# A change to a kernel

A Trainium2 kernel in raw Bass. Each change is traced through the code before it is run; then its result is given, and at the end why.

## The inputs

From the reference program:

~~~python
kernel_name = 'mk_xattn_ffn_d1_seqx_r4_ed9e60'
~~~

The reference program's inputs, by name, type and shape:

~~~text
x: float32 [2, 1024, 256]
ctx_1024: float32 [2, 154, 256]
L0_xattn_Wq: float32 [16, 256, 16]
L0_xattn_bq: float32 [16, 16]
L0_xattn_Wk: float32 [16, 256, 16]
L0_xattn_bk: float32 [16, 16]
L0_xattn_Wv: float32 [16, 256, 16]
L0_xattn_bv: float32 [16, 16]
L0_xattn_Wo: float32 [256, 256]
L0_xattn_bo: float32 [256]
L0_ffn_router_w: float32 [8, 256]
L0_ffn_w1: float32 [8, 1024, 256]
L0_ffn_w2: float32 [8, 256, 1024]
~~~

## The kernel

This version passes the check below. Parts that the changes do not touch are left out, as marked.

~~~python
import math
import numpy as np
import concourse.bass as bass
from concourse import mybir
from contextlib import ExitStack, nullcontext
B, S, D = 2, 1024, 256
KEYS = 154
HEADS, DK = 16, 16
E, HID = 8, 1024
TOK = B * S
P = 128
TILES = TOK // P
# ... lines 13 to 15 left out
GROUPS = HEADS // GH
QUADS = HEADS // 4
PAIRED = HEADS // 2
MACROS = TILES // 2
RING = 4
PAIR = 2 * P
PAIRS = (2 * TOK + E * (PAIR - 1)) // PAIR
SLOTS = 2 * PAIRS
ROW = D + 2
PICKS = 2 * TILES
# ... lines 26 to 30 left out
def xattn_moe_kernel(nc, x, ctxT, wq, bq, wk, bk, wv, bv, wo, bo, rwT, wexp,
                     ident, headmask, before, em8, count, tilecode, lane, out):
    fp32, f32r = mybir.dt.float32, mybir.dt.float32r
    bf16, fp16, i32 = mybir.dt.bfloat16, mybir.dt.float16, mybir.dt.int32
    ALU, ACT, AX = mybir.AluOpType, mybir.ActivationFunctionType, mybir.AxisListType
    rows = nc.dram_tensor("rows", [TOK + P, ROW], fp32).ap()
    qd = nc.dram_tensor("qd", [RING, 2, 32, PAIRED, PAIR], fp32).ap()
    md = nc.dram_tensor("md", [RING, 4 * PAIRED, PAIR], fp32).ap()
    with ExitStack() as ctx:
        def sb(name, shape, dt=fp32):
            return ctx.enter_context(nc.sbuf_tensor(name, shape, dt))
        def sem(name):
            return ctx.enter_context(nc.semaphore(name))
        id_sb = sb("id_sb", [P, P])
        mask_sb = sb("mask_sb", [P, GH])
        before_sb = sb("before_sb", [P, P])
        before_bf = sb("before_bf", [P, P], bf16)
        ones_bf = sb("ones_bf", [P, P], bf16)
        em8_sb = sb("em8_sb", [P, E])
        count_sb = sb("count_sb", [P, P])
        tilecode_sb = sb("tilecode_sb", [P, PICKS])
        lane_sb = sb("lane_sb", [P, 1])
# ... lines 53 to 61 left out
        XS = sb("XS", [P, TILES * D])
        xs = XS[:, :].rearrange("p (t d) -> p t d", t=TILES)
        LG = sb("LG", [P, TILES, E])
        HT = 2 * HJ * PAIR
        KBW = 2 * W1 + 4 * W2 + HT
        KB = sb("KB", [P, KBW], f32r)
        ws1 = KB[:, 0:2 * W1].rearrange("p (s w) -> p s w", s=2)
# ... lines 69 to 73 left out
        KS = kb_part(0, (B, PAIRED, 2 * KEYS), "b p k", b=B, p=PAIRED)
# ... lines 75 to 78 left out
        VP = sb("VP", [P, (B + 2) * 768 + 5 * 4 * P])
# ... lines 80 to 84 left out
        wraw1 = VP[:, 0:2 * W1].rearrange("p (e w) -> p e w", e=2)
# ... lines 86 to 94 left out
        KT = big[:, o2:o2 + GROUPS * B * KEYS].rearrange("p (g n) -> p g n", g=GROUPS)
# ... lines 96 to 111 left out
        OT = sb("OT", [P, GROUPS, PAIR])
        x1 = sb("x1", [P, 2, 2, D])
        st2 = sb("st2", [P, 2, 2, 6])
        mv2 = sb("mv2", [P, 2, 2, 4])
        xn2 = sb("xn2", [P, 2, 2, D])
# ... lines 117 to 147 stand in the diff
        tok_i = sb("tok_i", [P, SLOTS], i32)
# ... lines 149 to 154 stand in the diff
        t_split = sb("t_split", [1, PAIRS], i32)
        XG = big[:, WB:WB + 4 * ROW].rearrange("p (u c) -> p u c", u=4)
        xgT = sb("xgT", [P, 2, 2, KC, PAIR], f32r)
        wrow = sb("wrow", [P, 4, 2, 4])
        gtok = sb("gtok", [P, 4], i32)
# ... lines 160 to 168 left out
        ps_s = [ctx.enter_context(nc.psum_tensor(f"ps_s{u}", [P, 2, 512], fp32)) for u in range(2)]
# ... lines 170 to 175 stand in the diff
            return ps_a if m == 2 else ps_c
        ps_v = [ps_t[1], ps_t[0]]
        ld_k, ld_v, ld_q, ld_w, ld_c, ld_xa, ld_xb, ld_x0, ld_x1 = (sem(n) for n in
            ("ld_k", "ld_v", "ld_q", "ld_w", "ld_c", "ld_xa", "ld_xb", "ld_x0", "ld_x1"))
        zero_made, zero_stored, wts_made, wts_stored = (sem(n) for n in ("zero_made", "zero_stored", "wts_made", "wts_stored"))
        const_made, v_zeroed, kr_zeroed = (sem(n) for n in ("const_made", "v_zeroed", "kr_zeroed"))
# ... lines 182 to 198 left out
        bT_psum, rec_made, heads_made, hT_psum, OT_made = (sem(n) for n in
            ("bT_psum", "rec_made", "heads_made", "hT_psum", "OT_made"))
        xb_made, wo_psum, x1_made = sem("xb_made"), sem("wo_psum"), sem("x1_made")
        x1_stored = [sem(f"x1_stored{u}") for u in range(2)]
        xr_stored = [sem(f"xr_stored{u}") for u in range(2)]
# ... lines 204 to 212 stand in the diff
        xgT_psum, xgT_made, gtok_made, wr1, wrow_made = (sem(n) for n in
            ("xgT_psum", "xgT_made", "gtok_made", "wr1", "wrow_made"))
        up_psum, hid_made, hidT_lo, xgT_hi = (sem(n) for n in
            ("up_psum", "hid_made", "hidT_lo", "xgT_hi"))
        down_psum, low_made, ys_made, added = sem("down_psum"), sem("low_made"), sem("ys_made"), sem("added")
        dve_passed, pool_passed = sem("dve_passed"), sem("pool_passed")
        block = ctx.enter_context(nc.Block())
        def steps(step, last_steps=None):
            for m in range(0, MACROS if last_steps else MACROS + 2):
                step(m, lambda d: 0 <= m + d < MACROS)
            if last_steps:
                last_steps()
        def by_memory(m):
            return m // RING + int(m % RING > 0)
        LAST = MACROS - 1
        def value_bank(m, n):
            return (ps_s[n][:, 0, :] if m == LAST else (ps_a, ps_c)[n][:, :]).rearrange("p (q n) -> p q n", q=2)
        def tiles_of(t, m):
            return t[2 * m * P:(2 * m + 2) * P, :].rearrange("(i p) d -> p i d", p=P)
        PARTS1 = [slice(k * HID + h * (HID // 2), k * HID + (h + 1) * (HID // 2)) for h in range(2) for k in range(KC)]
        NP1 = len(PARTS1)
# ... lines 234 to 247 left out
        def table(t, s):
            return t[0:1, s:s + 1] if isinstance(s, int) else t[0:1, bass.ds(s, 1)]
# ... lines 250 to 257 left out
        def _(sp):
            sp.dma_start(ctx_sb, ctxT.rearrange("(c p) n -> p c n", p=P)).then_inc(ld_k, 16)
            sp.dma_start(wk_sb, wk.rearrange("(c p) n -> p c n", p=P)).then_inc(ld_k, 16)
            sp.dma_start(bk_sb[:, :], bk.rearrange("(g p) -> p g", p=P),
                         allow_slow_non_contiguous=True).then_inc(ld_k, 16)
# ... lines 263 to 273 left out
            def queries(m):
                u = m % RING
                if by_memory(m) > 1:
                    sp.wait_ge(qs_loaded[u], 32 * (by_memory(m) - 1))
                sp.wait_ge(q_lo_made, m + 1)
                for r in range(4):
                    sp.dma_start(qd[u, :, :, 2 * r:2 * r + 2, :].rearrange("s l g n -> l s g n"),
                                 Q2[32 * r:32 * r + 32, m % 2, :, :, :]).then_inc(qd_stored[u], 16)
            def maxima(m):
                u = m % RING
                if m >= RING:
# ... lines 285 to 306 stand in the diff
                if e:
                    sp.wait_ge(w1_loaded, 16 * e)
                sp.dma_start(wraw1[:, e % 2, :], wexp[e, :, 0:W1]).then_inc(w1_loaded, 16)
                if e >= 2:
                    sp.wait_ge(w2_lo, e - 1)
# ... lines 312 to 321 stand in the diff
            for e in range(2, E):
                load_expert(e)
        @block.gpsimd
        def _(pool):
            pool.memset(ones_bf[:, :], 1.0).then_inc(const_made, 1)
# ... lines 327 to 335 left out
            def wait_alone(s, n):
                pool.wait_ge(s, n)
                if not isinstance(n, int):
                    pool.sem_inc(pool_passed, 1)
# ... lines 340 to 397 left out
            def middle_keys(b):
                pool.wait_ge(km_hi, 2 * b + 2)
                for r in range(4):
                    if r:
                        pool.wait_ge(ks_mid, 4 * b + r)
# ... lines 403 to 408 stand in the diff
            rstd(0, mv1, var1_made, rstd1_made)
# ... lines 410 to 421 left out
            def step(m, has):
# ... lines 423 to 438 left out
                    low_queries(m + 4)
# ... lines 440 to 454 stand in the diff
                                        bass.IndirectOffsetOnAxis(gtok[:, n:n + 1], 0)).then_inc(xg_loaded[u % 2], 16)
# ... lines 456 to 470 stand in the diff
            for h in range(2):
# ... lines 472 to 491 left out
        def _(act):
# ... lines 493 to 595 left out
            def last_heads(i):
# ... lines 597 to 603 stand in the diff
                if i == 0:
# ... lines 605 to 612 stand in the diff
                    last_heads(i)
                for i in range(2):
                    last_xn2T(i)
            def step(m, has):
# ... lines 617 to 646 left out
                            high_keys(1, (j - 1) // 2)
# ... lines 648 to 657 stand in the diff
                act.wait_ge(w1_loaded, 16 * e + 16)
                for cols in PARTS1[2 * h:2 * h + 2]:
                    act.activation(ws1[:, 0, cols], raw(wraw1, e, cols), ACT.Copy).then_inc(w1_hi, 1)
            def split_w2(e, par):
                act.wait_ge(w2_loaded, 16 * e + 16)
                dst = ws2[:, par, 0, :] if isinstance(par, int) else ws2[:, bass.ds(par, 1), 0, :].squeeze(1)
# ... lines 664 to 669 stand in the diff
                for b in banks:
# ... lines 671 to 675 left out
                    act.activation(hid[:, b, :], ps_s[b // 2][:, b % 2, :], ACT.Gelu).then_inc(hid_made, 1)
            def scale_low(s, u, h):
                act.wait_ge(down_psum, 2 * s + h + 1)
                act.wait_ge(wrow_made, s + 1)
                if not isinstance(s, int) or s >= 1:
# ... lines 681 to 688 stand in the diff
            to_split = act.value_load(table(t_split, 0), min_val=0, max_val=E * E - 1)
# ... lines 690 to 709 left out
        def _(dve):
            def wait_alone(s, n):
                dve.wait_ge(s, n)
                if not isinstance(n, int):
                    dve.sem_inc(dve_passed, 1)
# ... lines 715 to 790 left out
            def maxima(m, n):
                i, k = n // 4, n % 4
                dve.wait_ge(s_psum, 8 * m + n + 1)
                dve.tensor_reduce(mx[:, i, :, 2 * k:2 * k + 2].rearrange("p a b -> p b a"),
                                  ps_s[n % 2][:, :, 0:2 * KEYS].rearrange("p b (h k) -> p b h k", h=2),
                                  AX.X, ALU.max).then_inc(mx_made, 1)
# ... lines 797 to 806 left out
            def normalise(m, i):
                dve.wait_ge(bT_psum, 2 * m + i + 1)
                turned = (ps_a, ps_c)[i][:, :].rearrange("p (h c) -> p h c", h=HEADS)
                dve.reciprocal(rec[:, i, :], turned[:, :, DK]).then_inc(rec_made, 1)
                dve.wait_ge(rec_made, 2 * m + i + 1)
                if m >= 1:
                    dve.wait_ge(hT_psum, m)
                dve.tensor_tensor(heads[:, i, :, :], turned[:, :, 0:DK],
                                  rec[:, i, :].unsqueeze(2).to_broadcast([P, HEADS, DK]), ALU.mult).then_inc(heads_made, 1)
            def add_residual(m, i):
                u = m % 2
                dve.wait_ge(wo_psum, 2 * m + i + 1)
                dve.wait_ge(xb_made, m + 1)
                if m >= 2:
                    dve.wait_ge(x1_stored[u], 16 * (m // 2))
                    dve.wait_ge(xn2_made, 2 * (m - 1))
                dve.tensor_tensor(x1[:, u, i, :], (ps_a, ps_c)[i][:, 0:D], xs[:, 2 * m + i, :], ALU.add).then_inc(x1_made, 1)
# ... lines 824 to 850 left out
            def last_statistics(i):
                u = LAST % 2
                dve.wait_ge(x1_made, 2 * LAST + i + 1)
                dve.bn_stats(st2[:, u, i, :], x1[:, u, i, :]).then_inc(st2_made, 1)
                dve.wait_ge(st2_made, 2 * LAST + i + 1)
                dve.bn_aggr(mv2[:, u, i, 0:2], st2[:, u, i, :]).then_inc(mv2_made, 1)
                dve.wait_ge(mv2_made, 2 * LAST + i + 1)
                dve.tensor_scalar(mv2[:, u, i, 2:3], mv2[:, u, i, 1:2], EPS, None, ALU.add).then_inc(var2_made, 1)
            def last_norm(i):
                u = LAST % 2
                dve.wait_ge(rstd2_made, LAST + i + 1)
                if i == 0:
                    dve.wait_ge(xn2_made, 2 * LAST)
                    dve.wait_ge(xr_stored[u], 16 * (LAST // 2))
# ... lines 865 to 885 stand in the diff
                        maxima(m + 2, n)
                if has(-2):
                    dve.wait_ge(lg_psum, m - 1)
                    dve.tensor_copy(LG[:, 2 * (m - 2):2 * (m - 2) + 2, :],
                                    ps_t[0][:, 0:2 * E].rearrange("p (i e) -> p i e", i=2)).then_inc(lg_made, 1)
# ... lines 891 to 896 stand in the diff
                    if has(2):
                        maxima(m + 2, n)
# ... lines 899 to 909 left out
                if has(-1):
# ... lines 911 to 934 stand in the diff
                                       r_st[0:1, :].unsqueeze(1).to_broadcast(wide), ALU.is_ge))
                then(dve.tensor_reduce(t_e[:, :], t_cmp[:, :, :], AX.X, ALU.add))
                then(dve.scalar_tensor_tensor(t_sum[:, :], t_e[:, 1:PAIRS + 1], float(E), t_e[:, 0:PAIRS],
# ... lines 938 to 940 left out
                then(dve.tensor_tensor(t_sum[:, :], t_e[:, 1:PAIRS + 1], t_e[:, 0:PAIRS], ALU.subtract))
                then(dve.scalar_tensor_tensor(t_new[:, 1:PAIRS + 1], t_e[:, 1:PAIRS + 1], -1.0, t_sum[:, :],
# ... lines 943 to 995 stand in the diff
                for n in range(2 * h, 2 * h + 2):
                    cols = PARTS1[n]
                    dve.wait_ge(w1_hi, NP1 * e + n + 1)
                    dve.tensor_tensor(ws1[:, 1, cols], raw(wraw1, e, cols), ws1[:, 0, cols].bitcast(fp32),
                                      ALU.subtract).then_inc(w1_lo, 1)
            def split_w2(e, par):
                dve.wait_ge(w2_hi, e + 1)
# ... lines 1003 to 1020 stand in the diff
                dve.wait_ge(xgT_psum, s + 1)
# ... lines 1022 to 1039 left out
            def low_part(s, u, banks):
                for b in banks:
                    js = slice(2 * b, 2 * b + 2)
                    dve.wait_ge(hid_made, 4 * s + b + 1)
# ... lines 1044 to 1049 stand in the diff
                low_part(0, 0, (2 * h, 2 * h + 1))
                with dve.If(to_split > 0):
# ... lines 1052 to 1077 left out
        def _(pe):
# ... lines 1079 to 1227 left out
            def router(m):
                pe.wait_ge(xn2T_made, m + 1)
                for i in range(2):
                    for c in range(KC):
# ... lines 1232 to 1237 stand in the diff
            q_product(0)
# ... lines 1239 to 1262 left out
            for n in range(5, 8):
# ... lines 1264 to 1269 stand in the diff
                xn2_transposes(LAST - 1)
                router(LAST - 1)
# ... lines 1272 to 1278 stand in the diff
                    wo_product(LAST, i)
                for i in range(2):
                    pe.wait_ge(xn2_made, 2 * LAST + i + 1)
# ... lines 1282 to 1293 left out
            def step(m, has):
# ... lines 1295 to 1346 left out
                if has(0):
                    for j in range(7, 10):
                        turned_scores(m, j)
                        if m == LAST and j == 8:
                            value_sums(m, 0)
# ... lines 1352 to 1372 stand in the diff
                    pe.wait_ge(xgT_made, s)
# ... lines 1374 to 1432 left out
def kernel(x, ctx_1024, L0_xattn_Wq, L0_xattn_bq, L0_xattn_Wk, L0_xattn_bk, L0_xattn_Wv, L0_xattn_bv,
# ... lines 1434 to 1465 left out
    for name, a in data.items():
        arrays[f"in_{name}"] = np.ascontiguousarray(a)
        args.append(nc.dram_tensor(f"in_{name}", a.shape, mybir.dt.from_np(a.dtype), kind="ExternalInput").ap())
# ... lines 1469 to 1472 left out
~~~

## The check

Each version is built for the chip and then run in the instruction-level simulator with its race detector on. The run must end, and the outputs must be finite and agree with the reference within bounds. A version can fail by a data race, a semaphore race, a deadlock, NaN or inf, wrong values, a read of memory that it has not written, or a refusal by the build. The simulator fills memory that was never written with NaN and refuses most reads of bytes that still belong to an earlier tile.

## Change 1, to the kernel above

~~~diff
--- before.py
+++ after.py
@@ -117,31 +117,40 @@
         xn2T = sb("xn2T", [P, KC, PAIR])
         zero = sb("zero", [P, ROW])
         wts = sb("wts", [P, TILES, 2])
-        r_a, r_b, r_o1, r_o2, r_ex = (sb(n, [P, TILES, E]) for n in ("r_a", "r_b", "r_o1", "r_o2", "r_ex"))
-        r_m1 = sb("r_m1", [P, TILES])
-        r_m2 = sb("r_m2", [P, TILES])
+        EARLY = TILES - 4
+        PORTIONS = (slice(0, EARLY), slice(EARLY, TILES))
+        r_a, r_b, r_ex = (sb(n, [P, TILES, E]) for n in ("r_a", "r_b", "r_ex"))
+        r_o = sb("r_o", [P, 2, TILES, E])
+        r_m = sb("r_m", [P, 2, TILES])
         r_c = sb("r_c", [P, TILES])
         r_e2 = sb("r_e2", [P, TILES])
         r_s = sb("r_s", [P, TILES])
-        r_pick = sb("r_pick", [P, TILES + 1, E], bf16)
-        r_rank = sb("r_rank", [P, TILES + 1, E])
-        r_i = sb("r_i", [P, E], i32)
-        r_i2 = sb("r_i2", [P, E], i32)
-        r_n = sb("r_n", [P, E])
-        r_p = sb("r_p", [P, 2, 4 + E])
-        r_st = sb("r_st", [P, E])
-        r_base = sb("r_base", [P, E])
+        r_pick = [sb(f"r_pick{n}", [P, (EARLY, TILES - EARLY + 1)[n], E], bf16) for n in range(2)]
+        r_sum = sb("r_sum", [P, E])
+        r_sum_bf = sb("r_sum_bf", [P, E], bf16)
+        r_at = sb("r_at", [P, 2, TILES, E])
+        r_i = sb("r_i", [1, E], i32)
+        r_i2 = sb("r_i2", [1, E], i32)
+        r_n = sb("r_n", [1, E])
+        r_lower = sb("r_lower", [1, E, E])
+        r_l = sb("r_l", [1, E, E])
+        r_st = sb("r_st", [1, E])
         r_pos = sb("r_pos", [P, 2, TILES])
-        pos_i = sb("pos_i", [P, PICKS], i32)
-        slot_i = sb("slot_i", [P, PICKS], i32)
-        slot_f = sb("slot_f", [P, PICKS])
-        lane_f = sb("lane_f", [P, PICKS])
-        o0 = PICKS * P // 2
-        at_lane = XS[:, 0:o0].bitcast(fp16).rearrange("p (n l) -> p n l", n=PICKS)
-        at_slot, coded = (XS[:, o0 + n * PICKS * PAIRS:o0 + (n + 1) * PICKS * PAIRS].bitcast(fp16)
-                          .rearrange("p (n l) -> p n l", n=PICKS) for n in range(2))
+        pos_i = sb("pos_i", [P, 2, TILES], i32)
+        slot_i = sb("slot_i", [P, 2, TILES], i32)
+        slot_f = sb("slot_f", [P, 2, TILES])
+        lane_f = sb("lane_f", [P, 2, TILES])
+        ES = TOK // P
+        at_lane, coded = [], []
+        for part in PORTIONS:
+            n = part.stop - part.start
+            for kind, o0 in ((at_lane, part.start * D), (coded, part.start * D + n * P)):
+                kind.append(XS[:, o0:o0 + n * P].bitcast(fp16).rearrange("p (k t l) -> p k t l", k=2, t=n))
+        slot_1 = sb("slot_1", [P, 2, TILES, ES], fp16)
+        o_code = sb("o_code", [P, 2, TILES, E], fp16)
         lane_1 = sb("lane_1", [P, 2])
-        pick_code = sb("pick_code", [P, PICKS], fp16)
+        pick_code = sb("pick_code", [P, 2, TILES], fp16)
+        code_c = sb("code_c", [P, SLOTS + ES])
         t_k = sb("t_k", [P, SLOTS, 2])
         t_a = sb("t_a", [P, SLOTS])
         t_b = sb("t_b", [P, SLOTS])
@@ -149,6 +158,7 @@
         t_cmp = sb("t_cmp", [1, PAIRS + 1, E])
         t_e = sb("t_e", [1, PAIRS + 1])
         t_sum = sb("t_sum", [1, PAIRS])
+        t_start = sb("t_start", [1, E], i32)
         t_pair = sb("t_pair", [1, PAIRS], i32)
         t_new = sb("t_new", [1, PAIRS + 1])
         t_used = sb("t_used", [1, 1], i32)
@@ -170,6 +180,9 @@
         ps_t = [ctx.enter_context(nc.psum_tensor(f"ps_t{u}", [P, 512], fp32)) for u in range(2)]
         ps_a = ctx.enter_context(nc.psum_tensor("ps_a", [P, 512], fp32))
         ps_c = ctx.enter_context(nc.psum_tensor("ps_c", [P, 512], fp32))
+        rank_banks = (ps_s[0][:, 1, :], ps_s[1][:, 0, :])
+        codes = ps_s[1][:, 1, 0:E * ES]
+        last_heads_banks = (ps_s[0][:, 1, :], ps_s[0][:, 0, :])
         def turned_maxima(m):
             return (ps_a if m < 2 else ps_c)[0:4 * PAIRED, 0:PAIR]
         def query_bank(m):
@@ -204,9 +217,9 @@
         st2_made, mv2_made, var2_made, rstd2_made, xn2_made = (sem(n) for n in ("st2_made", "mv2_made", "var2_made", "rstd2_made", "xn2_made"))
         xn2T_psum, xn2T_made, lg_psum, lg_made = (sem(n) for n in ("xn2T_psum", "xn2T_made", "lg_psum", "lg_made"))
         r_step, r_shift, r_exp, pick_made, rank_psum = (sem(n) for n in ("r_step", "r_shift", "r_exp", "pick_made", "rank_psum"))
-        at_slot_made, at_lane_made, coded_made, codes_psum = (sem(n) for n in
-            ("at_slot_made", "at_lane_made", "coded_made", "codes_psum"))
+        at_lane_made, coded_made, codes_psum = (sem(n) for n in ("at_lane_made", "coded_made", "codes_psum"))
         lane_made, code_made, pairs_made = sem("lane_made"), sem("code_made"), sem("pairs_made")
+        code_zeroed, starts_made, code_moved = sem("code_zeroed"), sem("starts_made"), sem("code_moved")
         w1_loaded, w1_hi, w1_lo = sem("w1_loaded"), sem("w1_hi"), sem("w1_lo")
         w2_loaded, w2_hi, w2_lo = sem("w2_loaded"), sem("w2_hi"), sem("w2_lo")
         xg_loaded = [sem(f"xg_loaded{u}") for u in range(2)]
@@ -285,22 +298,6 @@
                     sp.wait_ge(nm_loaded[u], 16 * (m // RING))
                 sp.wait_ge(nmT_made, m + 1)
                 sp.dma_start(md[u, :, :], nmT[:, :]).then_inc(md_stored[u], 16)
-            queries(1)
-            queries(2)
-            maxima(0)
-            queries(3)
-            def step(m, has):
-                if has(1):
-                    maxima(m + 1)
-                if has(-2):
-                    sp.wait_ge(x1_made, 2 * (m - 1))
-                    sp.dma_start(tiles_of(out, m - 2), x1[:, m % 2, :, :]).then_inc(x1_stored[m % 2], 16)
-                    sp.wait_ge(xn2_made, 2 * (m - 1))
-                    sp.dma_start(tiles_of(rows, m - 2)[:, :, 0:D], xn2[:, m % 2, :, :]).then_inc(xr_stored[m % 2], 16)
-                if has(4):
-                    queries(m + 4)
-            steps(step)
-            sp.wait_ge(bT_psum, TILES)
             def load_expert(e):
                 if e >= 2:
                     sp.wait_ge(w1_lo, NP1 * (e - 1))
@@ -312,10 +309,28 @@
                 if e:
                     sp.wait_ge(w2_loaded, 16 * e)
                 sp.dma_start(wraw2[:, e % 2, :], wexp[e, :, W1:WB]).then_inc(w2_loaded, 16)
-            load_expert(0)
-            sp.wait_ge(wts_made, 1)
-            sp.dma_start(rows[0:TOK, D:D + 2].rearrange("(t p) c -> p t c", p=P), wts[:, :, :],
-                         allow_slow_non_contiguous=True).then_inc(wts_stored, 16)
+            queries(1)
+            queries(2)
+            maxima(0)
+            queries(3)
+            def step(m, has):
+                if has(1):
+                    maxima(m + 1)
+                if m == MACROS + 1:
+                    sp.wait_ge(bT_psum, TILES)
+                    load_expert(0)
+                if has(-2):
+                    sp.wait_ge(x1_made, 2 * (m - 1))
+                    sp.dma_start(tiles_of(out, m - 2), x1[:, m % 2, :, :]).then_inc(x1_stored[m % 2], 16)
+                    sp.wait_ge(xn2_made, 2 * (m - 1))
+                    sp.dma_start(tiles_of(rows, m - 2)[:, :, 0:D], xn2[:, m % 2, :, :]).then_inc(xr_stored[m % 2], 16)
+                if has(4):
+                    queries(m + 4)
+            steps(step)
+            for n, part in enumerate(PORTIONS):
+                sp.wait_ge(wts_made, n + 1)
+                sp.dma_start(rows[part.start * P:part.stop * P, D:D + 2].rearrange("(t p) c -> p t c", p=P),
+                             wts[:, part, :], allow_slow_non_contiguous=True).then_inc(wts_stored, 16)
             load_expert(1)
             for u in range(2):
                 sp.wait_ge(xg_loaded[u], 32)
@@ -403,6 +418,15 @@
                     pool.tensor_copy(KS[32:64, b, 2 * r:2 * r + 2, :].rearrange("p g k -> p (g k)"),
                                      KM[b][32 * r:32 * r + 32, 0, :, :, :].rearrange("p g a k -> p (g a k)")).then_inc(ks_mid, 1)
                 pool.wait_ge(ks_mid, 4 * b + 4)
+            def pick_codes():
+                pool.wait_ge(ld_c, 80)
+                pool.tensor_scalar(lane_1[:, 0:1], lane_sb[:, :], float(TOK + 1), None, ALU.add).then_inc(lane_made, 1)
+                pool.tensor_scalar(lane_1[:, 1:2], lane_sb[:, :], -1.0, -float(3 * TOK + 1), ALU.mult, ALU.add).then_inc(lane_made, 1)
+                pool.memset(code_c[:, :], 0.0).then_inc(code_zeroed, 1)
+                pool.wait_ge(lane_made, 2)
+                for k in range(2):
+                    pool.tensor_scalar(pick_code[:, k, :], tilecode_sb[:, k * TILES:(k + 1) * TILES],
+                                       float(P) * (1 - 2 * k), lane_1[:, k:k + 1], ALU.mult, ALU.add).then_inc(code_made, 1)
             def next_norm1(m):
                 rstd(m, mv1, var1_made, rstd1_made)
                 norm1(m)
@@ -440,15 +464,15 @@
                 if m == 0:
                     pool.wait_ge(q_lo_made, m + 5)
                     middle_keys(1)
+                if m == 4:
+                    pick_codes()
             steps(step)
-            pool.wait_ge(ld_c, 80)
-            pool.tensor_scalar(lane_1[:, 0:1], lane_sb[:, :], float(TOK + 1), None, ALU.add).then_inc(lane_made, 1)
-            pool.tensor_scalar(lane_1[:, 1:2], lane_sb[:, :], -1.0, -float(3 * TOK + 1), ALU.mult, ALU.add).then_inc(lane_made, 1)
-            pool.wait_ge(lane_made, 2)
-            for k in range(2):
-                picks = slice(k * TILES, (k + 1) * TILES)
-                pool.tensor_scalar(pick_code[:, picks], tilecode_sb[:, picks], float(P) * (1 - 2 * k),
-                                   lane_1[:, k:k + 1], ALU.mult, ALU.add).then_inc(code_made, 1)
+            def first_low_w1():
+                for n, cols in enumerate(PARTS1):
+                    pool.wait_ge(w1_hi, n + 1)
+                    pool.tensor_tensor(ws1[:, 1, cols], wraw1[:, 0, cols], ws1[:, 0, cols].bitcast(fp32),
+                                       ALU.subtract).then_inc(w1_lo, 1)
+            first_low_w1()
             def gather(u, h):
                 n = 2 * (u % 2) + h
                 pool.indirect_dma_start(XG[:, n, :], None, rows,
@@ -456,15 +480,15 @@
             pool.wait_ge(zero_stored, 32)
             for u in range(2):
                 pool.wait_ge(xr_stored[u], 16 * MACROS // 2)
-            pool.wait_ge(wts_stored, 16)
-            pool.wait_ge(gtok_made, 1)
+            pool.wait_ge(wts_stored, 32)
             for u in range(2):
+                pool.wait_ge(gtok_made, u + 1)
                 for h in range(2):
                     gather(u, h)
             for u in range(2):
                 pool.wait_ge(x1_stored[u], 16 * MACROS // 2)
             def left_by(s):
-                wait_alone(gtok_made, s + 2)
+                wait_alone(gtok_made, s + 3)
                 wait_alone(xgT_made, s + 1)
                 wait_alone(wrow_made, s + 1)
             left_by(0)
@@ -597,7 +621,7 @@
                 act.wait_ge(hT_psum, LAST + i + 1)
                 if i == 0:
                     act.wait_ge(wo_psum, 2 * LAST)
-                act.activation(OT[:, :, i * P:(i + 1) * P], ps_s[i][:, 1, 0:D].rearrange("p (g n) -> p g n", g=GROUPS),
+                act.activation(OT[:, :, i * P:(i + 1) * P], last_heads_banks[i][:, 0:D].rearrange("p (g n) -> p g n", g=GROUPS),
                                ACT.Copy).then_inc(OT_made, 1)
             def last_xn2T(i):
                 act.wait_ge(xn2T_psum, LAST + i + 1)
@@ -605,8 +629,14 @@
                     act.wait_ge(lg_psum, LAST)
                 act.activation(xn2T[:, :, i * P:(i + 1) * P], ps_t[i][:, 0:D].rearrange("p (c n) -> p c n", c=KC),
                                ACT.Copy).then_inc(xn2T_made, 1)
+            def shares(n):
+                act.wait_ge(r_shift, 2 * n + 1)
+                act.activation(r_ex[:, PORTIONS[n], :], r_a[:, PORTIONS[n], :], ACT.Exp).then_inc(r_exp, 1)
+                act.wait_ge(r_shift, 2 * n + 2)
+                act.activation(r_e2[:, PORTIONS[n]], r_s[:, PORTIONS[n]], ACT.Exp).then_inc(r_exp, 1)
             def last_steps():
                 evac_values(LAST, 0)
+                shares(0)
                 evac_values(LAST, 1)
                 evac_xn2T(LAST - 1)
                 for i in range(2):
@@ -648,10 +678,6 @@
                 if has(2):
                     evac_maxima(m + 2)
             steps(step, last_steps)
-            act.wait_ge(r_shift, 1)
-            act.activation(r_ex[:, :, :], r_a[:, :, :], ACT.Exp).then_inc(r_exp, 1)
-            act.wait_ge(r_shift, 2)
-            act.activation(r_e2[:, :], r_s[:, :], ACT.Exp).then_inc(r_exp, 1)
             def raw(w, e, cols):
                 return w[:, e % 2, cols] if isinstance(e, int) else w[:, bass.ds(e % 2, 1), cols].squeeze(1)
             def split_w1(e, h):
@@ -664,6 +690,7 @@
                 act.activation(dst, raw(wraw2, e, slice(0, W2)), ACT.Copy).then_inc(w2_hi, 1)
             for h in range(2):
                 split_w1(0, h)
+            shares(1)
             def gelu(s, u, banks):
                 if not isinstance(s, int) or s >= 2:
                     act.wait_ge(down_psum, 2 * (s - 1))
@@ -681,8 +708,17 @@
                     act.wait_ge(ys_made, 2 * s + h - 1)
                 act.activation(y_low[:, h, :], ps_t[h][:, D:2 * D], ACT.Copy,
                                scale=wrow[:, u, h, 3:4]).then_inc(low_made, 1)
-            act.wait_ge(wts_made, 1)
+            act.wait_ge(wts_made, 2)
             act.activation(r_e2[:, 0:1], lane_sb[:, :], ACT.Gelu)
+            act.wait_ge(code_zeroed, 1)
+            act.wait_ge(starts_made, 1)
+            starts = [act.value_load(table(t_start, e), min_val=0, max_val=SLOTS - 2) for e in range(E)]
+            act.wait_ge(codes_psum, 1)
+            for e in range(E):
+                if e:
+                    act.wait_ge(code_moved, e)
+                act.activation(code_c[:, bass.ds(starts[e], ES)], codes[:, e * ES:(e + 1) * ES],
+                               ACT.Copy).then_inc(code_moved, 1)
             split_w2(0, 0)
             act.wait_ge(pairs_made, 1)
             read_used(act)
@@ -865,21 +901,11 @@
                     dve.wait_ge(xn2T_psum, LAST - 1)
                 dve.tensor_scalar(xn2[:, u, i, :], x1[:, u, i, :], mv2[:, u, i, 0:1], mv2[:, u, i, 3:4],
                                   ALU.subtract, ALU.mult).then_inc(xn2_made, 1)
-            def last_steps():
-                for i in range(2):
-                    normalise(LAST, i)
-                dve.wait_ge(lg_psum, LAST)
-                dve.tensor_copy(LG[:, TILES - 4:TILES - 2, :],
-                                ps_t[0][:, 0:2 * E].rearrange("p (i e) -> p i e", i=2)).then_inc(lg_made, 1)
-                add_residual(LAST, 0)
-                last_statistics(0)
-                add_residual(LAST, 1)
-                last_norm(0)
-                last_statistics(1)
-                last_norm(1)
-                for i in range(2):
-                    dve.wait_ge(lg_psum, LAST + i + 1)
-                    dve.tensor_copy(LG[:, TILES - 2 + i, :], ps_t[i][:, 0:E]).then_inc(lg_made, 1)
+            done = [0]
+            def then(ins):
+                done[0] += 1
+                ins.then_inc(r_step, 1)
+                dve.wait_ge(r_step, done[0])
             def step(m, has):
                 if has(2):
                     for n in range(3):
@@ -891,6 +917,10 @@
                 if has(-1):
                     for i in range(2):
                         normalise(m - 1, i)
+                if m == LAST:
+                    ranked_consts()
+                    choose(0)
+                    early_sum()
                 for n in range(3, 5):
                     if m == 0:
                         masked_keys(1, n - 3)
@@ -911,24 +941,66 @@
                     for i in range(2):
                         add_residual(m - 1, i)
                     statistics2(m - 1)
-            steps(step, last_steps)
-            done = [0]
-            def then(ins):
-                done[0] += 1
-                ins.then_inc(r_step, 1)
-                dve.wait_ge(r_step, done[0])
-            wide = [P, TILES, E]
-            bc_t = lambda a: a.unsqueeze(2).to_broadcast(wide)
-            bc_e = lambda a: a.unsqueeze(1).to_broadcast(wide)
-            dve.wait_ge(lg_made, MACROS + 1)
-            dve.wait_ge(ld_c, 80)
-            then(dve.tensor_copy(before_bf[:, :], before_sb[:, :]))
-            def top(src, m, o):
-                then(dve.tensor_reduce(m, src, AX.X, ALU.max))
-                then(dve.tensor_tensor(r_b[:, :, :], src, bc_t(m), ALU.is_ge))
-                then(dve.tensor_tensor(r_b[:, :, :], r_b[:, :, :], bc_e(em8_sb[:, :]), ALU.mult))
-                then(dve.tensor_reduce(r_c[:, :], r_b[:, :, :], AX.X, ALU.min))
-                then(dve.tensor_tensor(o, bc_e(em8_sb[:, :]), bc_t(r_c[:, :]), ALU.is_equal))
+            def choose(n):
+                part = PORTIONS[n]
+                lg = LG[:, part, :]
+                wide = [P, part.stop - part.start, E]
+                bc_t = lambda a: a.unsqueeze(2).to_broadcast(wide)
+                bc_e = lambda a: a.unsqueeze(1).to_broadcast(wide)
+                def top(src, k):
+                    then(dve.tensor_reduce(r_m[:, k, part], src, AX.X, ALU.max))
+                    then(dve.tensor_tensor(r_b[:, part, :], src, bc_t(r_m[:, k, part]), ALU.is_ge))
+                    then(dve.tensor_tensor(r_b[:, part, :], r_b[:, part, :], bc_e(em8_sb[:, :]), ALU.mult))
+                    then(dve.tensor_reduce(r_c[:, part], r_b[:, part, :], AX.X, ALU.min))
+                    then(dve.tensor_tensor(r_o[:, k, part, :], bc_e(em8_sb[:, :]), bc_t(r_c[:, part]), ALU.is_equal))
+                dve.wait_ge(lg_made, (MACROS - 2, MACROS + 1)[n])
+                dve.wait_ge(ld_c, 80)
+                top(lg, 0)
+                dve.tensor_tensor(r_a[:, part, :], lg, bc_t(r_m[:, 0, part]), ALU.subtract).then_inc(r_shift, 1)
+                then(dve.scalar_tensor_tensor(r_ex[:, part, :], r_o[:, 0, part, :], -3e38, lg, ALU.mult, ALU.add))
+                top(r_ex[:, part, :], 1)
+                dve.tensor_tensor(r_s[:, part], r_m[:, 1, part], r_m[:, 0, part], ALU.subtract).then_inc(r_shift, 1)
+                dve.tensor_tensor(r_pick[n][:, 0:part.stop - part.start, :], r_o[:, 0, part, :], r_o[:, 1, part, :],
+                                  ALU.add).then_inc(pick_made, 1)
+            def weights(n):
+                part = PORTIONS[n]
+                dve.wait_ge(r_exp, 2 * n + 2)
+                then(dve.tensor_reduce(r_c[:, part], r_ex[:, part, :], AX.X, ALU.add))
+                then(dve.reciprocal(wts[:, part, 0], r_c[:, part]))
+                dve.tensor_tensor(wts[:, part, 1], r_e2[:, part], wts[:, part, 0], ALU.mult).then_inc(wts_made, 1)
+            def places(n):
+                part = PORTIONS[n]
+                size = part.stop - part.start
+                both = [P, 2, size, E]
+                dve.wait_ge(rank_psum, n + 1)
+                rank = rank_banks[n][:, 0:size * E].rearrange("p (t e) -> p t e", e=E)
+                then(dve.tensor_tensor(r_at[:, :, part, :], rank.unsqueeze(1).to_broadcast(both), r_o[:, :, part, :], ALU.mult))
+                then(dve.tensor_reduce(r_pos[:, :, part], r_at[:, :, part, :], AX.X, ALU.add))
+                then(dve.tensor_copy(pos_i[:, :, part], r_pos[:, :, part]))
+                then(dve.tensor_scalar(slot_i[:, :, part], pos_i[:, :, part], 7, None, ALU.logical_shift_right))
+                then(dve.tensor_scalar(slot_f[:, :, part], slot_i[:, :, part], 0.0, None, ALU.max))
+                then(dve.scalar_tensor_tensor(lane_f[:, :, part], slot_f[:, :, part], -float(P), r_pos[:, :, part],
+                                              ALU.mult, ALU.add))
+            def lanes_of(n, k):
+                part = PORTIONS[n]
+                wide = [P, part.stop - part.start, P]
+                dve.tensor_tensor(at_lane[n][:, k, :, :], count_sb[:, :].unsqueeze(1).to_broadcast(wide),
+                                  lane_f[:, k, part].unsqueeze(2).to_broadcast(wide), ALU.is_equal).then_inc(at_lane_made, 1)
+            def slots_of(n):
+                part = PORTIONS[n]
+                size = part.stop - part.start
+                dve.wait_ge(code_made, 2)
+                then(dve.tensor_tensor(o_code[:, :, part, :], r_o[:, :, part, :],
+                                       pick_code[:, :, part].unsqueeze(3).to_broadcast([P, 2, size, E]), ALU.mult))
+                then(dve.tensor_tensor(slot_1[:, :, part, :],
+                                       count_sb[:, 0:ES].unsqueeze(1).unsqueeze(1).to_broadcast([P, 2, size, ES]),
+                                       slot_f[:, :, part].unsqueeze(3).to_broadcast([P, 2, size, ES]), ALU.is_equal))
+            def codes_of(n, k):
+                part = PORTIONS[n]
+                wide = [P, part.stop - part.start, E, ES]
+                dve.tensor_tensor(coded[n][:, k, :, :].rearrange("p t (e s) -> p t e s", s=ES),
+                                  o_code[:, k, part, :].unsqueeze(3).to_broadcast(wide),
+                                  slot_1[:, k, part, :].unsqueeze(2).to_broadcast(wide), ALU.mult).then_inc(coded_made, 1)
             def first_tables():
                 wide = [1, PAIRS + 1, E]
                 then(dve.tensor_tensor(t_cmp[:, :, :], count_sb[0:1, 0:PAIRS + 1].unsqueeze(2).to_broadcast(wide),
@@ -943,53 +1015,74 @@
                                               ALU.add, ALU.mult))
                 then(dve.scalar_tensor_tensor(t_split[:, :], t_new[:, 0:PAIRS], float(E), t_new[:, 1:PAIRS + 1],
                                               ALU.mult, ALU.add))
-            top(LG[:, :, :], r_m1[:, :], r_o1[:, :, :])
-            dve.tensor_tensor(r_a[:, :, :], LG[:, :, :], bc_t(r_m1[:, :]), ALU.subtract).then_inc(r_shift, 1)
-            then(dve.scalar_tensor_tensor(r_rank[:, 0:TILES, :], r_o1[:, :, :], -3e38, LG[:, :, :], ALU.mult, ALU.add))
-            top(r_rank[:, 0:TILES, :], r_m2[:, :], r_o2[:, :, :])
-            dve.tensor_tensor(r_s[:, :], r_m2[:, :], r_m1[:, :], ALU.subtract).then_inc(r_shift, 1)
-            then(dve.memset(r_pick[:, TILES, :], 0.0))
-            dve.tensor_tensor(r_pick[:, 0:TILES, :], r_o1[:, :, :], r_o2[:, :, :], ALU.add).then_inc(pick_made, 1)
-            dve.wait_ge(r_exp, 2)
-            then(dve.tensor_reduce(r_c[:, :], r_ex[:, :, :], AX.X, ALU.add))
-            then(dve.reciprocal(wts[:, :, 0], r_c[:, :]))
-            dve.tensor_tensor(wts[:, :, 1], r_e2[:, :], wts[:, :, 0], ALU.mult).then_inc(wts_made, 1)
-            dve.wait_ge(rank_psum, 1)
-            then(dve.tensor_copy(r_rank[:, :, :], ps_a[:, 0:(TILES + 1) * E].rearrange("p (t e) -> p t e", e=E)))
-            then(dve.tensor_scalar(r_i[:, :], r_rank[:, TILES, :], float(PAIR - 1), None, ALU.add))
-            then(dve.tensor_scalar(r_i2[:, :], r_i[:, :], 8, None, ALU.logical_shift_right))
-            then(dve.tensor_scalar(r_n[:, :], r_i2[:, :], 1.0, None, ALU.max))
-            then(dve.memset(r_p[:, :, :], 0.0))
-            then(dve.tensor_copy(r_p[:, 0, 4:4 + E], r_n[:, :]))
-            for n, d in enumerate((1, 2, 4)):
-                then(dve.tensor_tensor(r_p[:, 1 - n % 2, 4:4 + E], r_p[:, n % 2, 4:4 + E],
-                                       r_p[:, n % 2, 4 - d:4 + E - d], ALU.add))
-            then(dve.tensor_tensor(r_st[:, :], r_p[:, 1, 4:4 + E], r_n[:, :], ALU.subtract))
-            then(dve.tensor_scalar(r_base[:, :], r_st[:, :], float(PAIR), None, ALU.mult))
-            then(dve.tensor_tensor(r_a[:, :, :], r_rank[:, 0:TILES, :], bc_e(r_base[:, :]), ALU.add))
-            for k, o in ((0, r_o1), (1, r_o2)):
-                then(dve.tensor_tensor(r_b[:, :, :], r_a[:, :, :], o[:, :, :], ALU.mult))
-                then(dve.tensor_reduce(r_pos[:, k, :], r_b[:, :, :], AX.X, ALU.add))
-            then(dve.tensor_copy(pos_i[:, :], r_pos[:, :, :].rearrange("p k t -> p (k t)")))
-            then(dve.tensor_scalar(slot_i[:, :], pos_i[:, :], 7, None, ALU.logical_shift_right))
-            then(dve.tensor_scalar(slot_f[:, :], slot_i[:, :], 0.0, None, ALU.max))
-            dve.tensor_tensor(at_slot[:, :, :], count_sb[:, 0:SLOTS].unsqueeze(1).to_broadcast([P, PICKS, SLOTS]),
-                              slot_f[:, :].unsqueeze(2).to_broadcast([P, PICKS, SLOTS]),
-                              ALU.is_equal).then_inc(at_slot_made, 1)
-            dve.wait_ge(code_made, 2)
-            dve.wait_ge(at_slot_made, 1)
-            dve.tensor_tensor(coded[:, :, :], at_slot[:, :, :],
-                              pick_code[:, :].unsqueeze(2).to_broadcast([P, PICKS, SLOTS]),
-                              ALU.mult).then_inc(coded_made, 1)
-            then(dve.scalar_tensor_tensor(lane_f[:, :], slot_f[:, :], -float(P),
-                                          r_pos[:, :, :].rearrange("p k t -> p (k t)"), ALU.mult, ALU.add))
-            for k in range(4):
-                picks = slice(8 * k, 8 * k + 8)
-                dve.tensor_tensor(at_lane[:, picks, :], count_sb[:, :].unsqueeze(1).to_broadcast([P, 8, P]),
-                                  lane_f[:, picks].unsqueeze(2).to_broadcast([P, 8, P]),
-                                  ALU.is_equal).then_inc(at_lane_made, 1)
+            def ranked_consts():
+                lower = [1, E, E]
+                dve.wait_ge(ld_c, 80)
+                then(dve.tensor_copy(before_bf[:, :], before_sb[:, :]))
+                then(dve.tensor_tensor(r_lower[:, :, :], count_sb[0:1, 0:E].unsqueeze(2).to_broadcast(lower),
+                                       count_sb[0:1, 0:E].unsqueeze(1).to_broadcast(lower), ALU.is_gt))
+                then(dve.memset(r_pick[1][:, TILES - EARLY, :], 0.0))
+            def early_sum():
+                dve.wait_ge(pick_made, 1)
+                then(dve.tensor_reduce(r_sum[:, :], r_pick[0][:, :, :].rearrange("p t e -> p e t"), AX.X, ALU.add))
+                then(dve.tensor_copy(r_sum_bf[:, :], r_sum[:, :]))
+            def starts():
+                then(dve.tensor_scalar(r_i[:, :], rank_banks[1][0:1, (TILES - EARLY) * E:(TILES - EARLY + 1) * E],
+                                       float(PAIR - 1), None, ALU.add))
+                then(dve.tensor_scalar(r_i2[:, :], r_i[:, :], 8, None, ALU.logical_shift_right))
+                then(dve.tensor_scalar(r_n[:, :], r_i2[:, :], 1.0, None, ALU.max))
+                then(dve.tensor_tensor(r_l[:, :, :], r_lower[:, :, :], r_n[:, :].unsqueeze(1).to_broadcast([1, E, E]), ALU.mult))
+                then(dve.tensor_reduce(r_st[:, :], r_l[:, :, :], AX.X, ALU.add))
+                dve.tensor_scalar(t_start[:, :], r_st[:, :], 2.0, None, ALU.mult).then_inc(starts_made, 1)
+            def last_steps():
+                places(0)
+                for k in range(2):
+                    lanes_of(0, k)
+                slots_of(0)
+                for i in range(2):
+                    normalise(LAST, i)
+                dve.wait_ge(lg_psum, LAST)
+                dve.tensor_copy(LG[:, TILES - 4:TILES - 2, :],
+                                ps_t[0][:, 0:2 * E].rearrange("p (i e) -> p i e", i=2)).then_inc(lg_made, 1)
+                codes_of(0, 0)
+                add_residual(LAST, 0)
+                last_statistics(0)
+                add_residual(LAST, 1)
+                last_norm(0)
+                last_statistics(1)
+                last_norm(1)
+                weights(0)
+                for i in range(2):
+                    dve.wait_ge(lg_psum, LAST + i + 1)
+                    dve.tensor_copy(LG[:, TILES - 2 + i, :], ps_t[i][:, 0:E]).then_inc(lg_made, 1)
+                    if i == 0:
+                        codes_of(0, 1)
+            steps(step, last_steps)
+            choose(1)
+            weights(1)
+            places(1)
+            for k in range(2):
+                lanes_of(1, k)
+            slots_of(1)
+            for k in range(2):
+                codes_of(1, k)
+            starts()
+            def decoded(code, cols):
+                then(dve.tensor_scalar(t_a[:, cols], code, -1.0, None, ALU.mult))
+                then(dve.tensor_tensor(t_a[:, cols], code, t_a[:, cols], ALU.max))
+                then(dve.tensor_scalar(t_b[:, cols], code, 0.0, lane_1[:, 0:1], ALU.is_equal, ALU.mult))
+            dve.wait_ge(codes_psum, 1)
+            decoded(codes[:, 0:2], slice(0, 2))
+            dve.scalar_tensor_tensor(gtok[:, 0:2], t_a[:, 0:2], -1.0, t_b[:, 0:2], ALU.add, ALU.add).then_inc(gtok_made, 1)
             first_tables()
-            dve.tensor_copy(t_used[:, :], r_p[0:1, 1, 3 + E:4 + E]).then_inc(pairs_made, 1)
+            dve.tensor_tensor(t_used[:, :], r_st[:, E - 1:E], r_n[:, E - 1:E], ALU.add).then_inc(pairs_made, 1)
+            dve.wait_ge(code_moved, E)
+            code = code_c[:, 0:SLOTS]
+            decoded(code, slice(0, SLOTS))
+            dve.scalar_tensor_tensor(gtok[:, 2:4], t_a[:, 2:4], -1.0, t_b[:, 2:4], ALU.add, ALU.add).then_inc(gtok_made, 1)
+            then(dve.scalar_tensor_tensor(tok_i[:, :], t_a[:, :], -1.0, t_b[:, :], ALU.add, ALU.add))
+            then(dve.tensor_scalar(t_k[:, :, 0], code, 0.0, None, ALU.is_gt))
+            then(dve.tensor_scalar(t_k[:, :, 1], code, 0.0, None, ALU.is_lt))
             def raw(w, e, cols):
                 return w[:, e % 2, cols] if isinstance(e, int) else w[:, bass.ds(e % 2, 1), cols].squeeze(1)
             def split_w1(e, h):
@@ -1003,18 +1096,6 @@
                 hi, lo = (ws2[:, par, k, :] if isinstance(par, int) else ws2[:, bass.ds(par, 1), k, :].squeeze(1)
                           for k in range(2))
                 dve.tensor_tensor(lo, raw(wraw2, e, slice(0, W2)), hi.bitcast(fp32), ALU.subtract).then_inc(w2_lo, 1)
-            dve.wait_ge(codes_psum, 1)
-            code = ps_a[:, 0:SLOTS]
-            then(dve.tensor_scalar(t_a[:, :], code, -1.0, None, ALU.mult))
-            then(dve.tensor_tensor(t_a[:, :], code, t_a[:, :], ALU.max))
-            then(dve.tensor_scalar(t_b[:, :], code, 0.0, lane_1[:, 0:1], ALU.is_equal, ALU.mult))
-            dve.scalar_tensor_tensor(gtok[:, :], t_a[:, 0:4], -1.0, t_b[:, 0:4], ALU.add, ALU.add).then_inc(gtok_made, 1)
-            then(dve.scalar_tensor_tensor(tok_i[:, :], t_a[:, :], -1.0, t_b[:, :], ALU.add, ALU.add))
-            then(dve.tensor_scalar(t_k[:, :, 0], code, 0.0, None, ALU.is_gt))
-            then(dve.tensor_scalar(t_k[:, :, 1], code, 0.0, None, ALU.is_lt))
-            for h in range(2):
-                split_w1(0, h)
-            split_w2(0, 0)
             def columns(a, s):
                 return a[:, 2 * s:2 * s + 2] if isinstance(s, int) else a[:, bass.ds(2 * s, 2)]
             def take_rows(s, u, more):
@@ -1044,6 +1125,7 @@
                     dve.tensor_tensor(hidT[u % 2][:, 1, js, :], hid[:, b, :].rearrange("p (j n) -> p j n", j=2),
                                       hidT[u % 2][:, 0, js, :].bitcast(fp32), ALU.subtract).then_inc(hidT_lo, 1)
             take_rows(0, 0, True)
+            split_w2(0, 0)
             read_used(dve)
             to_split = dve.value_load(table(t_split, 0), min_val=0, max_val=E * E - 1)
             for h in range(2):
@@ -1232,6 +1314,31 @@
                         last = mm(ps_t[0][:, i * E:(i + 1) * E], xn2T[:, c, i * P:(i + 1) * P], rw_sb[:, c, :],
                                   start=c == 0, stop=c == KC - 1)
                 last.then_inc(lg_psum, 1)
+            def ranks(n):
+                size = PORTIONS[n].stop - PORTIONS[n].start
+                picks = r_pick[n]
+                pe.wait_ge(pick_made, n + 1)
+                pe.wait_ge(const_made, 2)
+                total = size + n
+                cols = rank_banks[n][:, 0:total * E].rearrange("p (t e) -> p t e", e=E)
+                mm(cols, before_bf[:, :], picks[:, :, :], start=True, stop=True)
+                if n:
+                    mm(cols, ones_bf[:, :], r_sum_bf[:, :].unsqueeze(1).to_broadcast([P, total, E]),
+                       start=False, stop=True, skip_group_check=True)
+                for t in range(total - 1):
+                    last = mm(cols[:, t + 1:total, :], ones_bf[:, :],
+                              picks[:, t:t + 1, :].to_broadcast([P, total - 1 - t, E]),
+                              start=False, stop=True, skip_group_check=True)
+                last.then_inc(rank_psum, 1)
+            def codes_by_expert(n, k):
+                size = PORTIONS[n].stop - PORTIONS[n].start
+                pe.wait_ge(at_lane_made, 2 * n + k + 1)
+                pe.wait_ge(coded_made, 2 * n + k + 1)
+                for t in range(size):
+                    last = mm(codes, at_lane[n][:, k, t, :], coded[n][:, k, t, :],
+                              start=n + k + t == 0, stop=n + k == 2 and t == size - 1, skip_group_check=True)
+                if n + k == 2:
+                    last.then_inc(codes_psum, 1)
             pe.wait_ge(ld_id, 16)
             xn_transposes(0)
             pe.wait_ge(ld_q, 16)
@@ -1264,6 +1371,7 @@
                 scores(1, n)
             maxima_transposes(1)
             def last_steps():
+                ranks(0)
                 value_sums(LAST, 1)
                 for i in range(2):
                     back_transposes(LAST, i)
@@ -1272,7 +1380,7 @@
                 for i in range(2):
                     pe.wait_ge(heads_made, 2 * LAST + i + 1)
                     for g in range(GROUPS):
-                        last = pe.transpose(ps_s[i][:, 1, g * P:(g + 1) * P],
+                        last = pe.transpose(last_heads_banks[i][:, g * P:(g + 1) * P],
                                             heads[:, i, g * GH:(g + 1) * GH, :].rearrange("p h c -> p (h c)"), id_sb[:, :])
                     last.then_inc(hT_psum, 1)
                 for i in range(2):
@@ -1352,21 +1460,11 @@
                 if has(2):
                     maxima_transposes(m + 2)
             steps(step, last_steps)
-            pe.wait_ge(pick_made, 1)
-            pe.wait_ge(const_made, 2)
-            cols = ps_a[:, 0:(TILES + 1) * E].rearrange("p (t e) -> p t e", e=E)
-            mm(cols, before_bf[:, :], r_pick[:, :, :], start=True, stop=True)
-            for t in range(TILES):
-                last = mm(cols[:, t + 1:TILES + 1, :], ones_bf[:, :],
-                          r_pick[:, t:t + 1, :].to_broadcast([P, TILES - t, E]),
-                          start=False, stop=True, skip_group_check=True)
-            last.then_inc(rank_psum, 1)
-            pe.wait_ge(coded_made, 1)
-            for n in range(PICKS):
-                if n % 8 == 0:
-                    pe.wait_ge(at_lane_made, n // 8 + 1)
-                last = mm(ps_a[:, 0:SLOTS], at_lane[:, n, :], coded[:, n, :], start=n == 0, stop=n == PICKS - 1)
-            last.then_inc(codes_psum, 1)
+            for k in range(2):
+                codes_by_expert(0, k)
+            ranks(1)
+            for k in range(2):
+                codes_by_expert(1, k)
             def row_transposes(s, u):
                 pe.wait_ge(xg_loaded[u % 2], 32 * (s // 2) + 32)
                 if not isinstance(s, int) or s >= 1:
~~~

### Trace

**Step 1. Hunks in order.**
- Buffers: `r_o1/r_o2` become `r_o`. `r_m1/r_m2` become `r_m`. `r_rank` and `r_p` go. `r_pick` splits in two. `r_sum`, `r_at`, `r_lower`, `slot_1`, `o_code`, `code_c` and `t_start` are new. `at_lane` and `coded` get two portions inside XS.
- PSUM: `rank_banks` = `ps_s[0][:,1]`, `ps_s[1][:,0]`; `codes` = `ps_s[1][:,1,0:128]`; `last_heads_banks` = `ps_s[0][:,1]`, `ps_s[0][:,0]`.
- Semaphores: `code_zeroed`, `starts_made`, `code_moved` are new; `at_slot_made` goes.
- SP: `load_expert(0)` moves into step 9, and the weights are stored in two DMAs.
- Pool: `pick_codes` at m == 4, `first_low_w1`, and gather waits on `wts_stored` 32 and `gtok_made` u+1.
- ACT: `shares(0)` in `last_steps`, `shares(1)` after `split_w1(0, h)`, and eight copies of codes into `code_c`.
- DVE: `choose(0)` at m == LAST, then `places`, `lanes_of`, `slots_of`, `codes_of`, `weights`, `starts`, and decoding in two passes.
- PE: `ranks(0)` first in `last_steps`, then codes, `ranks(1)`, codes.

**Step 2. Portions and logits.** TILES = 16, MACROS = 8, EARLY = 12. At step m = 7 the LG copy writes tiles 10 and 11 and brings `lg_made` to m-1 = 6. `choose(0)` follows it and waits for MACROS-2 = 6, so tiles 0..11 are present. `choose(1)` waits for 9: 6, plus one for tiles 12..13, plus two for tiles 14 and 15.

**Step 3. XS overlay.** Early `at_lane` takes fp32 columns 0..1535 (2·12·128 fp16), and early `coded` takes 1536..3071. Together they cover tiles 0..11. `add_residual(LAST, i)` reads tiles 14 and 15, columns 3584..4095, and only `lanes_of(1, k)` and `codes_of(1, k)` touch those, later in the DVE queue with semaphore waits between. No live tile is overwritten.

**Step 4. Ranks.** For n = 0, total = 12 and t runs 0..10. For n = 1, total = 5: the strict-before product, the ones product of `r_sum_bf` (at most 12, exact in bf16), then t = 0..3. Column 4 holds the full count, because its own picks are zeroed in `ranked_consts`. `pick_made` 2 comes after `early_sum` in the DVE stream, whose `then` waits have completed. The values are right.

**Step 5. Banks of ranks and heads.** Does the heads transpose for i = 0 overwrite ranks in `ps_s[0][:,1]`? It waits on `heads_made` 2·7+1, and DVE issues `normalise(LAST, 0)` after `places(0)`, whose PSUM read ends in a `then` wait. For i = 1 the bank is `ps_s[0][:,0]`, the value bank of `value_bank(LAST, 0)`. The `heads_made` wait follows `bT_psum`, hence the value evacuation, although the body of `back_transposes` is left out. `codes` is a bank of its own, so `ranks(1)` with start=True in `ps_s[1][:,0]` clears no bit of it.

**Step 6. Slots.** A local rank is at most 2047, so a slot is at most 15 and ES = 16 suffices. PAIRS = 6136 // 256 = 23, SLOTS = 46, and `code_c` has 62 columns. The largest start, 44, ends at 60. The copies run in expert order and are chained by `code_moved`, so expert e+1 overwrites the zero tail of e. `r_lower[e, j]` = e > j gives the exclusive prefix, and `t_start` is twice that. `t_used` = `r_st[7] + r_n[7]` is the total. Sound.

**Step 7. Exponentials against the second maximum.** In `choose(n)`:
`dve.tensor_tensor(r_a[:, part, :], lg, ..., ALU.subtract).then_inc(r_shift, 1)`
then `then(dve.scalar_tensor_tensor(r_ex[:, part, :], r_o[:, 0, part, :], -3e38, lg, ...))`
then `top(r_ex[:, part, :], 1)`, which reads `r_ex` twice (maximum and is_ge). The next `r_shift` increment comes only after that.
In ACT, `shares(n)`: `act.wait_ge(r_shift, 2 * n + 1)`, then `act.activation(r_ex[:, PORTIONS[n], :], r_a[...], ACT.Exp)`.
The removed code kept the masked logits in `r_rank[:, 0:TILES, :]`, so `r_ex` belonged to ACT alone. Now both engines write the same bytes.

Does anything order them for n = 1? DVE makes `r_shift` = 3 at the subtract. ACT's wait for 3 is then met and the Exp writes `r_ex[:, 12:16, :]`. DVE in the same interval writes `r_ex[:, 12:16, :]` and reads it in `top`. Between r_shift 3 and r_shift 4 DVE waits only on its own `r_step`. Its first `r_exp` wait is in `weights(1)`, after `choose(1)`. ACT waits for 4 only before the `r_e2` activation, after the write. In front of `shares(1)` ACT has `split_w1(0, h)`, gated by `w1_loaded`, which waits for `bT_psum` 16 and says nothing of `choose(1)`. The two writes are unordered.

**Step 8. The n = 0 instance.** ACT reaches `shares(0)` after `evac_values(LAST, 0)`. Whether that already follows DVE's `choose(0)` depends on left-out lines, so this instance is only possible. It cannot close the n = 1 instance.

**Step 9. Effect on values.** If Exp lands between DVE's write and the reduction, the second maximum is taken over exponentials, top-2 is wrong, or DVE overwrites the exponentials and the sum in `weights` is of raw masked logits. With ACT late, the numbers come out right. The unordered pair exists either way.

**Step 10. Codes read by two engines.** ACT's copies and DVE's `decoded(codes[:, 0:2], ...)` both wait only for `codes_psum` 1 and read `ps_s[1][:,1]`. The Trainium skill's PSUM page says even two reads by different engines in one bank and quadrant collide. That is a second fault of the same class, met later; whether the simulator flags read against read is not shown.

**Step 11. Deadlock and counts.** `places(0)` needs `ranks(0)`, which needs `pick_made` 1 from step 7: no cycle. `weights(0)` needs `r_exp` 2 from `shares(0)`, which needs `r_shift` 2: met. `weights(1)` needs `r_exp` 4, hence `w1_loaded`, hence `bT_psum` 16, which PE gives without it. `gtok_made` 1 and 2 serve the gathers for u = 0 and 1, and `left_by` moves to s+3. `wts_stored` 32 matches two DMAs. Pool's `w1_lo` increments for expert 0 stand in for DVE's removed ones, four for four. `first_low_w1` uses SBUF operands only, legal on Pool.

**Step 12. Weighing.** The new operands look legal and the buffers grow by only a few KiB, so a build refusal is unlikely. The first fault expected is the unordered ACT write and DVE write/read of `r_ex[:, 12:16, :]`, present on every schedule, ahead of the `codes` bank clash. The race detector should report a data race.

Verdict before the run: it fails with a data race (chance of passing: 4 in 100).

### Result

The version failed with a data race.

~~~text
RaceCondition: Single-core race (core 0)
WRITE(r_ex) without proper synchronization with prior op READ(r_ex) which is DVE instruction #250, but this WRITE is only synchronized with DVE instructions through #247.
Prior Instruction I-3948 : DVE TensorTensor wait:S[r_step]>=10 out=[dt.float32@r_b_set:[[128, 128], [1, 96]]] in=[dt.float32@r_ex_set:[[128, 128], [1, 96]], dt.float32@r_m_set+16:[[32, 128], [1, 12], [0, 8]]] op=AluOpType.is_ge  update:S[r_step]++1
Current Instruction I-1337 : ACT Activation wait:S[r_shift]>=1 out=[dt.float32@r_ex_set:[[128, 128], [1, 96]]] in=[dt.float32@r_a_set:[[128, 128], [1, 96]], 0, 1, 0] func=ActivationFunctionType.Exp  update:S[r_exp]++1
~~~

## Trying a fix

Step 7 names this fault; the run shows the n = 0 instance that step 8 left open. `[1, 96]` is 12 tiles by 8 experts, and `r_step` 10 precedes `is_ge` in `top(..., 1)`. Masked logits need DVE-only bytes. Step 10's `codes` clash needs ordered reads.

~~~diff
--- before.py
+++ after.py
@@ -715,4 +715,5 @@
             starts = [act.value_load(table(t_start, e), min_val=0, max_val=SLOTS - 2) for e in range(E)]
             act.wait_ge(codes_psum, 1)
+            act.wait_ge(gtok_made, 1)
             for e in range(E):
                 if e:
@@ -958,6 +959,6 @@
                 top(lg, 0)
                 dve.tensor_tensor(r_a[:, part, :], lg, bc_t(r_m[:, 0, part]), ALU.subtract).then_inc(r_shift, 1)
-                then(dve.scalar_tensor_tensor(r_ex[:, part, :], r_o[:, 0, part, :], -3e38, lg, ALU.mult, ALU.add))
-                top(r_ex[:, part, :], 1)
+                then(dve.scalar_tensor_tensor(r_at[:, 0, part, :], r_o[:, 0, part, :], -3e38, lg, ALU.mult, ALU.add))
+                top(r_at[:, 0, part, :], 1)
                 dve.tensor_tensor(r_s[:, part], r_m[:, 1, part], r_m[:, 0, part], ALU.subtract).then_inc(r_shift, 1)
                 dve.tensor_tensor(r_pick[n][:, 0:part.stop - part.start, :], r_o[:, 0, part, :], r_o[:, 1, part, :],
~~~

`r_at` is used by DVE alone; `places(n)` rewrites each portion only after `choose(n)` has finished reading it, so `r_ex` belongs to ACT until `weights(n)` and no memory is added. The new `gtok_made` wait needs only DVE work that precedes any `code_moved` wait, so it closes no cycle; increment 2 follows all eight copies. The remaining risk is a hidden fault in bank reuse against left-out lines or in the dynamic copies. Chance of passing: 66 in 100.

The patched version failed with a semaphore race.

~~~text
SemaphoreRace: DVE (I-4204) increments semaphore 210:w1_lo from 4 to 5 and is not ordered after SP (I-170)'s wait for it >= 4, which can be met by Pool (I-419) (incremented it to 3), Pool (I-421) (incremented it to 4) and also by Pool (I-419) (incremented it to 3) and this update: on hardware the wait may pass after either.
~~~

### A second try, on top of the first

The first fault is gone: the run passes the `r_ex` report and shows another that it hid. SP's wait for `w1_lo` >= 4 is `load_expert(2)`, NP1 * (2 - 1) with NP1 = 4. `first_low_w1` gives the counts 1 to 4 on Pool; the message names Pool's steps to 3 and 4. DVE's step from 4 to 5 is the first low part of expert 1. The change moved expert 0's four increments from DVE, where program order put them before the fifth, to Pool. The DVE increment now follows neither SP's wait nor all of Pool's increments, so it could stand in for Pool's fourth. DVE must first see all four. One wait after `split_w2(0, 0)`, before the branch on `to_split`, covers every later `split_w1`; `w1_hi` and `w2_lo` keep one incrementing engine at the printed places.

~~~diff
--- before.py
+++ after.py
@@ -1128,4 +1128,5 @@
             take_rows(0, 0, True)
             split_w2(0, 0)
+            dve.wait_ge(w1_lo, NP1)
             read_used(dve)
             to_split = dve.value_load(table(t_split, 0), min_val=0, max_val=E * E - 1)
~~~

DVE's fifth increment of `w1_lo` now follows Pool's four, so it cannot stand in for one that SP counts. The wait itself is met by Pool alone, and Pool needs only `w1_hi` 1 to 4, which ACT gives after `w1_loaded` 16, ahead of anything DVE withholds here. It stands outside loops and branches, so its count is a constant. A further hidden fault in the left-out dynamic loop is the main risk. Chance of passing: 73 in 100.

The patched version passed the check.

The check passes: neither the `r_ex` report nor the `w1_lo` report remains. Giving the masked logits DVE-only bytes and ordering the two engines' increments cures both faults; the patched version was not run on a chip. The `gtok_made` hunk never ran alone, so whether the check needs it is not shown; its ground is the PSUM rule that step 10 cites, and it keeps ACT's and DVE's reads of the `codes` bank apart. That expert 1's DVE increments follow the new `w1_lo` wait rests on left-out lines.

## Why change 1 failed

Two rules decide the case. From the first message and the code: a semaphore value covers only the work up to its increment. The earlier kernel masked into `r_rank`; ACT was the only writer of `r_ex`, and DVE read it after `r_exp` 2.

From the second message: an increment that a wait for at least a count does not count, but that could stand in for one that it counts, must be ordered after that wait or after the increments that it counts. Before the change, DVE made expert 0's `w1_lo` increments too, so its own order gave that.

The Trainium skill's architecture overview calls unsynced access by independent engines a real hazard, so on a chip the `r_ex` fault could pick wrong experts or weights (not run).

The trace in hindsight. The forecast was right; step 7 decided it, with the right buffer and wait.
- Step 8 left the n = 0 instance open, and the message settles it: that instance is real. Printed lines point the same way: `value_sums(m, 0)` at j == 8 is issued before `ranks(0)`.
- Step 12's "first fault expected" at `r_ex[:, 12:16, :]` is false: the run reported tiles 0..11. The n = 1 pair was never reported.
- Step 7's "belonged to ACT alone": DVE read `r_ex` too, after `r_exp` 2. Its "first `r_exp` wait is in `weights(1)`" holds only counted from the n = 1 interval: `weights(0)` waits for `r_exp` 2 before `choose(1)`.
- Step 3's "only `lanes_of(1, k)` and `codes_of(1, k)` touch those": late `at_lane` is 3072..3583, so only `codes_of` does.
- Step 10's "both wait only for `codes_psum` 1": ACT also waits for `code_zeroed` and `starts_made`. Its clash still stood; the patched version orders it with `act.wait_ge(gtok_made, 1)`.

Step 5 leaned on left-out lines. Step 11's "four for four" holds as a count of `w1_lo`, but it did not ask what orders Pool's increments before DVE's later ones. The first try missed that too, and the second run reported it; the patched version adds `dve.wait_ge(w1_lo, NP1)`.

To carry over. When a change reuses a buffer as scratch on one engine, check that waits order the other engine's write either after the last scratch read or, with its own readers done, before the first scratch write, and test every portion. When it moves increments to another engine, check for each wait that every increment it does not count, but that could stand in for one that it counts, is ordered after the wait or after the increments that it counts.
